# A change to a kernel

A Trainium2 kernel in raw Bass. Each change is traced through the code before it is run; then its result is given, and at the end why.

## The inputs

The reference program's inputs, by name, type and shape:

~~~text
L0_attn_hidden_states: float32 [4, 1024, 256]
L0_attn_Wq: float32 [256, 256]
L0_attn_bq: float32 [256]
L0_attn_Wk: float32 [256, 256]
L0_attn_bk: float32 [256]
L0_attn_Wv: float32 [256, 256]
L0_attn_bv: float32 [256]
L0_attn_Wo: float32 [256, 256]
L0_attn_bo: float32 [256]
L0_attn_emb_rel_k: float32 [1, 9, 16]
L0_attn_emb_rel_v: float32 [1, 9, 16]
L0_ffn_gate_w: float32 [256, 8]
L0_ffn_gate_b: float32 [8]
L0_ffn_w1: float32 [8, 256, 1024]
L0_ffn_w3: float32 [8, 256, 1024]
L0_ffn_w2: float32 [8, 1024, 256]
~~~

## The kernel

This version passes the check below. Parts that the changes do not touch are left out, as marked.

~~~python
import concourse.bass as bass
from concourse import mybir
from contextlib import ExitStack
F32 = mybir.dt.float32
BF16 = mybir.dt.bfloat16
ALU = mybir.AluOpType
ACT = mybir.ActivationFunctionType
AX = mybir.AxisListType
P = 128
NB, L, E = 4, 1024, 256
H, D = 16, 16
T = NB * L
NT = T // P
TB = L // P
KC = E // P
CH = 512
NC = T // CH
CT = CH // P
W = 4
NM = 2 * W + 1
HG = 4
NG = NB * H // HG
# ... lines 23 to 25 left out
BW = P + 2 * W
X = 8
F = 1024
FC = F // P
TS = 2 * P
NS = 2 * T // TS + X - 1
# ... lines 32 to 36 left out
def after(eng, sem, value):
    if not (isinstance(value, int) and value <= 0):
        eng.wait_ge(sem, value)
def scratch(nc):
    def dram(name, shape, dt):
        return nc.dram_tensor(name, shape, dt, kind="Internal").ap()
# ... lines 43 to 55 left out
        def sb(name, shape, dt=F32):
            return ctx.enter_context(nc.sbuf_tensor("a_" + name, shape, dt))
        def ps(name, shape, dt=F32):
            return ctx.enter_context(nc.psum_tensor("a_" + name, shape, dt))
        def sem(name):
            return ctx.enter_context(nc.semaphore("a_" + name))
# ... lines 62 to 70 left out
        xt = sb("xt", [P, CT, E])
# ... lines 72 to 79 left out
        part = [sb(f"part{i}", [P, 2 * KC, CH], BF16) for i in range(3)]
# ... lines 81 to 87 left out
        w_in, const_ok, x_in = sem("w_in"), sem("const_ok"), sem("x_in")
# ... lines 89 to 95 left out
        x_v = x.rearrange("(n i p) e -> n p i e", p=P, i=CT)
# ... lines 97 to 174 left out
                    def link(ins, k):
                        ins.then_inc(dchain, 1)
                        dve.wait_ge(dchain, n * STEPS + k)
# ... lines 178 to 270 left out
                            last = nc.tensor.transpose(pT[:, k, i * P:(i + 1) * P], xn[:, i, k * P:(k + 1) * P], c["ident"][:])
# ... lines 272 to 305 left out
def band_scores(nc, c, dr, band, bmax):
    with ExitStack() as ctx:
        def sb(name, shape, dt=F32):
            return ctx.enter_context(nc.sbuf_tensor("b_" + name, shape, dt))
        def sem(name):
            return ctx.enter_context(nc.semaphore("b_" + name))
        BUF = 2
        q = sb("q", [P, BUF, E])
        ks = sb("ks", [P, BUF, NM * E])
        prod = sb("prod", [P, BUF, NM, H, D])
        dot = sb("dot", [P, BUF, NM * H])
        q_in = [sem(f"q_in{i}") for i in range(BUF)]
        mul_ok, sum_ok, chain = sem("mul_ok"), sem("sum_ok"), sem("chain")
        q_v = dr["q"].rearrange("(n p) e -> n p e", p=P)
        def windows(n):
            v = dr["k"][0:T, :].rearrange("(n p) e -> n p e", p=P)[n]
            return bass.AP(v.tensor, v.offset, [[E, P], [1, NM * E]])
        with nc.Block() as block:
            @block.sync
            def _(sp):
                def load(t, u):
                    sp.dma_start(q[:, u, :], q_v[t]).then_inc(q_in[u], 16)
                    sp.dma_start(ks[:, u, :], windows(t)).then_inc(q_in[u], 16)
                for u in range(BUF):
                    load(u, u)
                with sp.Fori(0, NT // BUF - 1) as r:
                    for u in range(BUF):
                        sp.wait_ge(mul_ok, BUF * r + u + 1)
                        load(BUF * r + BUF + u, u)
            @block.gpsimd
            def _(pool):
                with pool.Fori(0, NT // BUF) as r:
                    for u in range(BUF):
                        pool.wait_ge(q_in[u], 32 * r + 32)
                        pool.wait_ge(sum_ok, BUF * r)
                        nc.gpsimd.tensor_tensor(
                            prod[:, u].rearrange("p m h d -> p m (h d)"), ks[:, u, :].rearrange("p (m e) -> p m e", m=NM),
                            q[:, u:u + 1, :].broadcast_to([P, NM, E]), ALU.mult).then_inc(mul_ok, 1)
# ... lines 344 to 356 left out
def attention(nc, c, dr, bmax, neg, oa, dst, zero_out):
# ... lines 358 to 360 left out
    with ExitStack() as ctx:
        def sb(name, shape, dt=F32):
            return ctx.enter_context(nc.sbuf_tensor("t_" + name, shape, dt))
        def ps(name, shape, dt=F32):
            return ctx.enter_context(nc.psum_tensor("t_" + name, shape, dt))
        def sem(name):
            return ctx.enter_context(nc.semaphore("t_" + name))
        def sems(name):
            return [sem(f"{name}{i}") for i in range(2)]
# ... lines 370 to 389 left out
        s1_ok, mx_ok, chain, mparts_ok, mt_ps_ok, mt_ok, m_in = (
            sem("s1_ok"), sem("mx_ok"), sem("chain"), sem("mparts_ok"), sem("mt_ps_ok"), sem("mt_ok"), sem("m_in"))
        s2_ok, exp_ok, pv_ok, ot_ok, otT_ok, oa_ok = (
            sem("s2_ok"), sem("exp_ok"), sem("pv_ok"), sem("ot_ok"), sem("otT_ok"), sem("oa_ok"))
# ... lines 394 to 403 left out
        with nc.Block() as block:
            @block.sync
            def _(sp):
                def load1(g, u):
                    for dst, src in ((q1, sq), (k1, sk)):
                        sp.dma_start(dst[0:ROWS, u], src[g]).then_inc(in1[u], 16)
                def load2(g, b, gg, u):
                    for dst, src in ((q2, sq), (k2, sk)):
                        sp.dma_start(dst[0:ROWS, u], src[g]).then_inc(in2[u], 16)
# ... lines 413 to 421 left out
                sp.dma_start(xn[:], dr["xn"].rearrange("(n p) e -> p n e", p=P)).then_inc(xn_in, 16)
                maximum(0, 0)
                load2(1, 0, 1, 1)
                def step(g, b2, g2, u, more1=True, more2=True):
                    if more1:
                        sp.wait_ge(s1_ok, XS * (g + 2))
                        load1(g + 3, 1 - u)
                    maximum(g + 1, 1 - u)
                    if more2:
                        sp.wait_ge(pv_ok, 2 * TB * (g + 1))
                        load2(g + 2, b2, g2, u)
# ... lines 433 to 445 left out
            def _(pool):
                for u in range(2):
                    nc.gpsimd.memset(k2[ROWS:ROWS + MROWS, u], 1.0).then_inc(ones_ok, 1)
                pool.wait_ge(zero_out, 16 * N_ZERO)
                pool.wait_ge(xn_in, 16)
                for t in range(NT):
                    for k in range(2):
                        nc.gpsimd.indirect_dma_start(
                            out=dr["xs"], out_offset=bass.IndirectOffsetOnAxis(ap=dst[:, t, k:k + 1], axis=0),
                            in_=xn[:, t, :], in_offset=None).then_inc(sent, 16)
                pool.wait_ge(sent, 32 * NT)
# ... lines 457 to 494 left out
                        last = nc.tensor.transpose(misc[:, i * P:(i + 1) * P], ot[:, i * P:(i + 1) * P], c["ident"][:])
# ... lines 496 to 537 left out
            def _(dve):
# ... lines 539 to 541 left out
                def maxima(b, v):
                    def link(ins, k):
                        ins.then_inc(chain, 1)
                        dve.wait_ge(chain, g * CHAIN + k)
                    g, u = NG // NB * b + v, v % 2
                    for n in range(XS):
                        dve.wait_ge(s1_ok, g * XS + n + 1)
                        nc.vector.reduce_max(mx[:, n // (2 * TB), n // 2 % TB, n % 2:n % 2 + 1],
                                             s1[:, turn(u, n, XS), :], AX.X).then_inc(mx_ok, 1)
# ... lines 551 to 556 left out
                    nc.vector.tensor_tensor(neg_v[:, b, v], mparts[:, 0], mparts[:, 1], ALU.add).then_inc(mparts_ok, 1)
# ... lines 558 to 568 left out
            def _(act):
                def copy_sums(g, half):
                    act.wait_ge(pv_ok, 2 * TB * g + TB * (half + 1))
                    after(act, otT_ok, 2 * g + half)
                    nc.scalar.copy(ot[:], po[:]).then_inc(ot_ok, 1)
                oa_v = oa[:].rearrange("p (b s i) (g h) v -> p b s g i h v", i=CT, s=2, h=HG)
                def keep_rows(b, v, half):
                    act.wait_ge(otT_ok, 2 * (NG // NB * b + v) + half + 1)
                    nc.scalar.copy(oa_v[:, b, half, v],
                                   misc[:].rearrange("p (i h v) -> p i h v", h=HG, v=VW)[:, :, :, 0:D + 1]).then_inc(oa_ok, 1)
                def exps(b, v, before=None):
                    g, u = NG // NB * b + v, v % 2
                    for n in range(XS):
                        k = n // HG
                        act.wait_ge(s2_ok, g * XS + n + 1)
                        if n % HG == 0:
                            after(act, pv_ok, freed(g, u, k, 2 * TB))
                        nc.scalar.activation(pr[:, turn(u, k, 2 * TB), n % HG], s2[:, turn(u, n, XS)], ACT.Exp).then_inc(exp_ok, 1)
                        if n == 3 and before:
                            copy_sums(g - 1, 1)
                        if n == 16 and before:
                            keep_rows(*before, 1)
                        if n == 36:
                            copy_sums(g, 0)
                        if n == 48:
                            keep_rows(b, v, 0)
                final = NG // NB - 1
                exps(0, 0)
                for v in range(1, final + 1):
                    exps(0, v, (0, v - 1))
                with act.Fori(1, NB) as b:
                    exps(b, 0, (b - 1, final))
                    for v in range(1, final + 1):
# ... lines 602 to 817 stand in the diff
        def sb(name, shape, dt=F32):
            return ctx.enter_context(nc.sbuf_tensor("r_" + name, shape, dt))
        def sem(name):
            return ctx.enter_context(nc.semaphore("r_" + name))
        KMAX = T // TS
        iota_e = sb("iota_e", [P, X])
        iota_k = sb("iota_k", [P, KMAX])
        iota_s = sb("iota_s", [1, NS])
        iota_i = sb("iota_i", [P, NS], I32)
        tri = sb("tri", [P, P], BF16)
# ... lines 828 to 831 left out
        first = sb("first", [P, 2, NT])
# ... lines 833 to 841 left out
        slots = sb("slots", [P, X])
# ... lines 843 to 845 left out
        pick = sb("pick", [P, 2, NT, X])
# ... lines 847 to 851 left out
        made, chain, gap_ok, eg_ok, chosen_ok, count_ok, dst_ok = (
            sem("made"), sem("chain"), sem("gap_ok"), sem("eg_ok"), sem("chosen_ok"), sem("count_ok"), sem("dst_ok"))
# ... lines 854 to 858 left out
        with nc.Block() as block:
            @block.sync
            def _(sp):
                sp.wait_ge(made, CONST)
                v = dr["xs"].rearrange("(z p r) e -> z p (r e)", p=P, r=6)
                for i in range(N_ZERO):
                    sp.dma_start(v[i], zero[:]).then_inc(zero_out, 16)
            @block.gpsimd
            def _(pool):
                count = [0]
                def then(ins):
                    count[0] += 1
                    ins.then_inc(made, 1)
# ... lines 872 to 882 left out
            def _(dve):
                count = [0]
                def then(ins):
                    count[0] += 1
                    ins.then_inc(chain, 1)
                    dve.wait_ge(chain, count[0])
# ... lines 889 to 901 left out
                nc.vector.tensor_tensor(chosen[:], hot[:, 0], hot[:, 1], ALU.add).then_inc(chosen_ok, 1)
# ... lines 903 to 910 left out
                a, step = 0, 1
                while step < NT:
                    then(nc.vector.tensor_copy(scan[:, 1 - a, 0:step, :], scan[:, a, 0:step, :]))
                    then(nc.vector.tensor_tensor(scan[:, 1 - a, step:, :], scan[:, a, step:, :], scan[:, a, 0:NT - step, :], ALU.add))
                    a, step = 1 - a, 2 * step
# ... lines 916 to 919 left out
                b, step = 0, 1
                while step < X:
                    then(nc.vector.tensor_copy(ends[:, 1 - b, 0:step], ends[:, b, 0:step]))
                    then(nc.vector.tensor_tensor(ends[:, 1 - b, step:], ends[:, b, step:], ends[:, b, 0:X - step], ALU.add))
                    b, step = 1 - b, 2 * step
# ... lines 925 to 928 left out
                then(nc.vector.tensor_tensor(place[:], place[:], over_n(start[:]), ALU.add))
                for k in range(2):
                    then(nc.vector.tensor_tensor(pick[:, k], hot[:, k], place[:], ALU.mult))
                    then(nc.vector.tensor_reduce(where[:, k, :], pick[:, k], AX.X, ALU.add))
                then(nc.vector.tensor_tensor(past[:], iota_s[:].rearrange("p (s o) -> p s o", o=1).broadcast_to([1, NS, X]),
                                             ends[0:1, b, :].rearrange("p (o e) -> p o e", o=1).broadcast_to([1, NS, X]), ALU.is_ge))
                then(nc.vector.tensor_reduce(tab[:], past[:], AX.X, ALU.add))
                then(nc.vector.tensor_scalar_min(tab[:], tab[:], float(X - 1)))
                then(nc.vector.tensor_copy(table[:], tab[:]))
                nc.vector.tensor_copy(dst[:], where[:].rearrange("p k n -> p n k")).then_inc(dst_ok, 1)
            @block.scalar
            def _(act):
                act.wait_ge(gap_ok, 1)
                nc.scalar.activation(eg[:], gap[:], ACT.Exp).then_inc(eg_ok, 1)
            @block.tensor
            def _(pe):
                pe.wait_ge(made, CONST)
# ... lines 946 to 952 stand in the diff
        def ps(name, shape, dt=F32):
            return ctx.enter_context(nc.psum_tensor("e_" + name, shape, dt))
        def sem(name):
            return ctx.enter_context(nc.semaphore("e_" + name))
        def sems(name):
# ... lines 958 to 964 stand in the diff
        xr = sb("xr", [P, 2, ST, E])
        xT = sb("xT", [P, 2, KC, TS])
# ... lines 967 to 973 stand in the diff
        xt_ps, xt_ok, a_ok, g_ok, h_ok, y_ps, y_ok = (
# ... lines 975 to 1025 stand in the diff
                                                    start=(k == 0), stop=(k == KC - 1))
                    last.then_inc(a_ok, 1)
                def outputs(s, u, f):
                    pe.wait_ge(h_ok, s * FC + f + 1)
                    if f == 0:
                        after(pe, y_ok, s)
                    for i in range(ST):
                        last = nc.tensor.matmul(py[:, i, 0:E], hT[:, u, f, i * P:(i + 1) * P], w2s[:, u, f, :],
# ... lines 1034 to 1042 stand in the diff
                        hidden(s, u, f)
                        if f >= LAG:
                            outputs(s, u, f - LAG)
                        elif not first:
# ... lines 1047 to 1086 stand in the diff
    with ExitStack() as ctx:
        def sb(name, shape, dt=F32):
            return ctx.enter_context(nc.sbuf_tensor("c_" + name, shape, dt))
        def sem(name):
            return ctx.enter_context(nc.semaphore("c_" + name))
        BUF = 4
        y = sb("y", [P, BUF, 2, E])
        half = sb("half", [P, BUF, E])
        o = sb("o", [P, BUF, E])
        y_in, part_ok, o_ok, o_out = (
            [sem(f"y_in{i}") for i in range(BUF)], sem("part_ok"), sem("o_ok"), [sem(f"o_out{i}") for i in range(BUF)])
        out_v = out.rearrange("(n p) e -> n p e", p=P)
        with nc.Block() as block:
            @block.gpsimd
            def _(pool):
                for t in range(NT):
                    u = t % BUF
                    after(pool, o_ok, t - BUF + 1)
                    for k in range(2):
                        nc.gpsimd.indirect_dma_start(
                            out=y[:, u, k, :], out_offset=None, in_=dr["ys"],
                            in_offset=bass.IndirectOffsetOnAxis(ap=dst[:, t, k:k + 1], axis=0)).then_inc(y_in[u], 16)
            @block.vector
            def _(dve):
                with dve.Fori(0, NT // BUF) as r:
                    for u in range(BUF):
# ... lines 1113 to 1115 left out
                        nc.vector.scalar_tensor_tensor(out=half[:, u, :], in0=y[:, u, 0, :], scalar=gates[:, t, 0:1],
                                                       in1=res[:, t, :], op0=ALU.mult, op1=ALU.add).then_inc(part_ok, 1)
                        dve.wait_ge(part_ok, t + 1)
                        nc.vector.scalar_tensor_tensor(out=o[:, u, :], in0=y[:, u, 1, :], scalar=gates[:, t, 1:2],
                                                       in1=half[:, u, :], op0=ALU.mult, op1=ALU.add).then_inc(o_ok, 1)
            @block.sync
            def _(sp):
                with sp.Fori(0, NT // BUF) as r:
                    for u in range(BUF):
                        t = BUF * r + u
                        sp.wait_ge(o_ok, t + 1)
                        sp.dma_start(out_v[t], o[:, u, :]).then_inc(o_out[u], 16)
                for u in range(BUF):
                    sp.wait_ge(o_out[u], 16 * NT // BUF)
def constants(nc, c):
    with ExitStack() as ctx:
        made = ctx.enter_context(nc.semaphore("const_made"))
        with nc.Block() as block:
            @block.gpsimd
            def _(pool):
                count = [0]
                def then(ins):
                    count[0] += 1
                    ins.then_inc(made, 1)
# ... lines 1140 to 1145 left out
                then(nc.gpsimd.affine_select(out=c["far"][:], in_=c["far"][:], compare_op=ALU.is_ge, fill=0.0, base=0,
                                             pattern=[[1, BW]], channel_multiplier=-1))
                then(nc.gpsimd.affine_select(out=c["far"][:], in_=c["far"][:], compare_op=ALU.is_ge, fill=0.0, base=2 * W,
                                             pattern=[[-1, BW]], channel_multiplier=1))
                then(nc.gpsimd.memset(c["edge"][:], 0.0))
                first = c["edge"][:].rearrange("p (b i) m -> p b i m", i=TB)[:, :, 0, :]
                final = c["edge"][:].rearrange("p (b i) m -> p b i m", i=TB)[:, :, TB - 1, :]
                then(nc.gpsimd.affine_select(out=first, in_=first, compare_op=ALU.is_ge, fill=FAR, base=-W,
                                             pattern=[[0, NB], [1, NM]], channel_multiplier=1))
                then(nc.gpsimd.affine_select(out=final, in_=final, compare_op=ALU.is_ge, fill=FAR, base=P - 1 + W,
                                             pattern=[[0, NB], [-1, NM]], channel_multiplier=-1))
def build(nc, x, Wq, bq, Wk, bk, Wv, bv, Wo, bo, rel_k, rel_v, gate_w, gate_b, w1, w3, w2, out, stages=9):
    with ExitStack() as ctx:
        def sb(name, shape, dt=F32):
            return ctx.enter_context(nc.sbuf_tensor(name, shape, dt))
        c = dict(ident=sb("ident", [P, P]), ident16=sb("ident16", [P, P], BF16), far=sb("far", [P, BW], BF16),
                 edge=sb("edge", [P, NT, NM]))
# ... lines 1163 to 1165 left out
        dr = scratch(nc)
        band = sb("band", [P, NT, NM, H])
        neg = sb("neg", [P, NT, H])
        oa = sb("oa", [P, NT, H, D + 1])
        dst = sb("dst", [P, NT, 2], mybir.dt.int32)
        gates = sb("gates", [P, NT, 2])
        table = sb("table", [1, NS], mybir.dt.int32)
        constants(nc, c)
        with ExitStack() as early:
            def sb_early(name, shape, dt=F32):
                return early.enter_context(nc.sbuf_tensor(name, shape, dt))
            bmax = sb_early("bmax", [P, NT, H])
            logits = sb_early("logits", [P, NT, X])
            norm_and_project(nc, c, dr, x, Wq, bq, Wk, bk, Wv, bv, rel_k, gate_w, gate_b, band, logits)
            if stages < 2: return
            zero = sb_early("zero", [P, 6 * E])
            zero_out = early.enter_context(nc.semaphore("zero_out"))
            route(nc, c, dr, logits, dst, gates, table, zero, zero_out)
            if stages == 2: return
# ... lines 1185 to 1197 stand in the diff
def kernel(**inputs):
    import numpy as _np
    import concourse.bacc as _bacc
    from concourse.bass_utils import run_bass_kernel_spmd as _run
    nc = _bacc.Bacc("TRN2", target_bir_lowering=False, num_devices=1)
    arrays, args = {}, []
    for name in _INS:
        a = _np.ascontiguousarray(inputs[name])
        arrays[f"in_{name}_dram"] = a
        args.append(nc.dram_tensor(f"in_{name}_dram", a.shape, mybir.dt.from_np(a.dtype), kind="ExternalInput").ap())
    args.append(nc.dram_tensor("out_0_dram", (NB, L, E), F32, kind="ExternalOutput").ap())
# ... lines 1209 to 1211 left out
~~~

## The check

Each version is built for the chip and then run in the instruction-level simulator with its race detector on. The run must end, and the outputs must be finite and agree with the reference within bounds. A version can fail by a data race, a semaphore race, a deadlock, NaN or inf, wrong values, a read of memory that it has not written, or a refusal by the build. The simulator fills memory that was never written with NaN and refuses most reads of bytes that still belong to an earlier tile.

## Change 1, to the kernel above

~~~diff
--- before.py
+++ after.py
@@ -602,216 +602,6 @@
                         exps(b, v, (b, v - 1))
                 copy_sums(NG - 1, 1)
                 keep_rows(NB - 1, final, 1)
-def finish(nc, c, dr, x, Wo, bo, rel_v, band, neg, oa, res):
-    with ExitStack() as ctx:
-        def sb(name, shape, dt=F32):
-            return ctx.enter_context(nc.sbuf_tensor("f_" + name, shape, dt))
-        def ps(name, shape, dt=F32):
-            return ctx.enter_context(nc.psum_tensor("f_" + name, shape, dt))
-        def sem(name):
-            return ctx.enter_context(nc.semaphore("f_" + name))
-        M0 = P // H
-        R1 = (NM - M0) * H
-        wo = sb("wo", [P, KC, E])
-        bob = sb("bob", [P, E])
-        rv = sb("rv", [P, 2, D])
-        pick = sb("pick", [P, H, M0])
-        hsel = sb("hsel", [P, H])
-        rvm = sb("rvm", [P, 2, H, D])
-        vs = sb("vs", [P, 2, NM, E])
-        xt = sb("xt", [P, 2, E])
-        bs = sb("bs", [P, 2, NM * H])
-        e = sb("e", [P, 2, NM * H])
-        prod = sb("prod", [P, 2, NM, E])
-        eT0 = sb("eT0", [P, 2, P])
-        eT1 = sb("eT1", [R1, 2, P])
-        es = sb("es", [P, H])
-        z = sb("z", [P, H])
-        rz = sb("rz", [P, H])
-        o1 = sb("o1", [P, E])
-        o2 = sb("o2", [P, E])
-        o3 = sb("o3", [P, E])
-        on = sb("on", [P, 2, E])
-        onT = sb("onT", [P, 2, KC, P])
-        y = sb("y", [P, E])
-        pe_t = ps("pe_t", [P, CH])
-        prv = ps("prv", [P, CH])
-        pon = ps("pon", [P, CH])
-        py = ps("py", [P, CH])
-        w_in, set_ok, v_in = sem("w_in"), sem("set_ok"), [sem(f"v_in{i}") for i in range(2)]
-        bs_ok, e_ok, prod_ok, et_ps_ok, et_ok, rv_ok = (
-            sem("bs_ok"), sem("e_ok"), sem("prod_ok"), sem("et_ps_ok"), sem("et_ok"), sem("rv_ok"))
-        chain, on_ok, on_ps_ok, ont_ok, y_ok, res_ok = (
-            sem("chain"), sem("on_ok"), sem("on_ps_ok"), sem("ont_ok"), sem("y_ok"), sem("res_ok"))
-        x_v = x.rearrange("(n p) e -> n p e", p=P)
-        def windows(n):
-            v = dr["v"][0:T, :].rearrange("(n p) e -> n p e", p=P)[n]
-            return bass.AP(v.tensor, v.offset, [[E, P], [1, NM * E]])
-        with nc.Block() as block:
-            @block.sync
-            def _(sp):
-                sp.dma_start(wo[:], Wo.rearrange("(k p) e -> p k e", p=P)).then_inc(w_in, 16)
-                sp.dma_start(bob[:], bo.rearrange("(o e) -> o e", o=1).broadcast_to([P, E])).then_inc(w_in, 16)
-                for m in range(NM):
-                    r = m % M0 * H
-                    sp.dma_start(rv[r:r + H, m // M0, :], rel_v[0, m:m + 1, :].broadcast_to([H, D])).then_inc(w_in, 16)
-                def load(t, u):
-                    sp.dma_start(vs[:, u].rearrange("p m e -> p (m e)"), windows(t)).then_inc(v_in[u], 16)
-                    sp.dma_start(xt[:, u, :], x_v[t]).then_inc(v_in[u], 16)
-                load(0, 0)
-                load(1, 1)
-                with sp.Fori(0, NT // 2 - 1) as r:
-                    for u in range(2):
-                        sp.wait_ge(res_ok, 2 * r + u + 1)
-                        load(2 * r + 2 + u, u)
-            @block.gpsimd
-            def _(pool):
-                nc.gpsimd.memset(pick[:], 0.0).then_inc(set_ok, 1)
-                pool.wait_ge(set_ok, 1)
-                nc.gpsimd.affine_select(out=pick[:], in_=pick[:], compare_op=ALU.not_equal, fill=1.0, base=0,
-                                        pattern=[[-1, H], [-H, M0]], channel_multiplier=1).then_inc(set_ok, 1)
-                with pool.Fori(0, NT // 2) as r:
-                    for u in range(2):
-                        t = 2 * r + u
-                        pool.wait_ge(e_ok, t + 1)
-                        pool.wait_ge(v_in[u], 32 * r + 32)
-                        pool.wait_ge(on_ok, 2 * r)
-                        nc.gpsimd.tensor_tensor(
-                            prod[:, u].rearrange("p m (h d) -> p (m h) d", d=D),
-                            vs[:, u].rearrange("p m (h d) -> p (m h) d", d=D),
-                            e[:, u, :].rearrange("p (q o) -> p q o", o=1).broadcast_to([P, NM * H, D]),
-                            ALU.mult).then_inc(prod_ok, 1)
-            @block.vector
-            def _(dve):
-                dve.wait_ge(set_ok, 2)
-                nc.vector.tensor_reduce(hsel[:], pick[:], AX.X, ALU.add).then_inc(chain, 1)
-                dve.wait_ge(chain, 1)
-                dve.wait_ge(w_in, 16 * (2 + NM))
-                for k, rows in ((0, P), (1, R1)):
-                    last = nc.vector.tensor_tensor(
-                        rvm[0:rows, k], rv[0:rows, k, :].rearrange("p (o d) -> p o d", o=1).broadcast_to([rows, H, D]),
-                        hsel[0:rows, :].rearrange("p (h o) -> p h o", o=1).broadcast_to([rows, H, D]), ALU.mult)
-                last.then_inc(chain, 1)
-                BASE, STEPS = 2, 6
-                def shifted(t, u):
-                    nc.vector.tensor_tensor(bs[:, u, :].rearrange("p (m h) -> p m h", h=H), band[:, t],
-                                            neg[:, t].rearrange("p (o h) -> p o h", o=1).broadcast_to([P, NM, H]), ALU.add).then_inc(bs_ok, 1)
-                def rows(t, u, r):
-                    def link(ins, k):
-                        ins.then_inc(chain, 1)
-                        dve.wait_ge(chain, t * STEPS + BASE + k)
-                    dve.wait_ge(prod_ok, t + 1)
-                    nc.vector.tensor_reduce(es[:], e[:, u, :].rearrange("p (m h) -> p h m", h=H), AX.X, ALU.add).then_inc(chain, 1)
-                    nc.vector.tensor_reduce(o1[:], prod[:, u].rearrange("p m e -> p e m"), AX.X, ALU.add).then_inc(chain, 1)
-                    dve.wait_ge(chain, t * STEPS + BASE + 2)
-                    nc.vector.tensor_tensor(z[:], es[:], oa[:, t, :, D], ALU.add).then_inc(chain, 1)
-                    nc.vector.tensor_tensor(o2[:].rearrange("p (h d) -> p h d", d=D), o1[:].rearrange("p (h d) -> p h d", d=D),
-                                            oa[:, t, :, 0:D], ALU.add).then_inc(chain, 1)
-                    dve.wait_ge(chain, t * STEPS + BASE + 4)
-                    nc.vector.reciprocal(rz[:], z[:]).then_inc(chain, 1)
-                    dve.wait_ge(rv_ok, t + 1)
-                    nc.vector.tensor_tensor(o3[:], o2[:], prv[:, 0:E], ALU.add).then_inc(chain, 1)
-                    dve.wait_ge(chain, t * STEPS + BASE + 6)
-                    nc.vector.tensor_tensor(on[:, u, :].rearrange("p (h d) -> p h d", d=D),
-                                            o3[:].rearrange("p (h d) -> p h d", d=D),
-                                            rz[:].rearrange("p (h o) -> p h o", o=1).broadcast_to([P, H, D]),
-                                            ALU.mult).then_inc(on_ok, 1)
-                def result(t, u):
-                    dve.wait_ge(y_ok, t + 1)
-                    nc.vector.tensor_tensor(y[:], py[:, 0:E], xt[:, u, :], ALU.add).then_inc(yc, 1)
-                    dve.wait_ge(yc, t + 1)
-                    nc.vector.tensor_tensor(res[:, t, :], y[:], bob[:], ALU.add).then_inc(res_ok, 1)
-                yc = sem("yc")
-                shifted(0, 0)
-                shifted(1, 1)
-                rows(0, 0, 0)
-                with dve.Fori(0, NT // 2 - 1) as r:
-                    shifted(2 * r + 2, 0)
-                    rows(2 * r + 1, 1, r)
-                    result(2 * r, 0)
-                    shifted(2 * r + 3, 1)
-                    rows(2 * r + 2, 0, r)
-                    result(2 * r + 1, 1)
-                rows(NT - 1, 1, 0)
-                result(NT - 2, 0)
-                result(NT - 1, 1)
-            @block.scalar
-            def _(act):
-                def exps(t, u):
-                    act.wait_ge(bs_ok, t + 1)
-                    nc.scalar.activation(e[:, u, :], bs[:, u, :], ACT.Exp).then_inc(e_ok, 1)
-                def columns(t, u):
-                    act.wait_ge(et_ps_ok, t + 1)
-                    nc.scalar.copy(eT0[:, u, :], pe_t[:, 0:P])
-                    nc.scalar.copy(eT1[:, u, :], pe_t[0:R1, P:2 * P]).then_inc(et_ok, 1)
-                def normed(t, u):
-                    act.wait_ge(on_ps_ok, t + 1)
-                    nc.scalar.copy(onT[:, u], pon[:, 0:E].rearrange("p (k t) -> p k t", k=KC)).then_inc(ont_ok, 1)
-                exps(0, 0)
-                columns(0, 0)
-                exps(1, 1)
-                with act.Fori(0, NT // 2 - 1) as r:
-                    columns(2 * r + 1, 1)
-                    normed(2 * r, 0)
-                    exps(2 * r + 2, 0)
-                    columns(2 * r + 2, 0)
-                    normed(2 * r + 1, 1)
-                    exps(2 * r + 3, 1)
-                columns(NT - 1, 1)
-                normed(NT - 2, 0)
-                normed(NT - 1, 1)
-            @block.tensor
-            def _(pe):
-                def columns(t, u):
-                    pe.wait_ge(e_ok, t + 1)
-                    after(pe, et_ok, t)
-                    nc.tensor.transpose(pe_t[:, 0:P], e[:, u, 0:P], c["ident"][:])
-                    nc.tensor.transpose(pe_t[0:R1, P:2 * P], e[:, u, P:P + R1], c["ident"][:]).then_inc(et_ps_ok, 1)
-                def relative(t, u):
-                    pe.wait_ge(et_ok, t + 1)
-                    after(pe, on_ok, t)
-                    nc.tensor.matmul(prv[:, 0:E], eT0[:, u, :], rvm[:, 0].rearrange("p h d -> p (h d)"), start=True, stop=False)
-                    nc.tensor.matmul(prv[:, 0:E], eT1[:, u, :], rvm[0:R1, 1].rearrange("p h d -> p (h d)"),
-                                     start=False, stop=True).then_inc(rv_ok, 1)
-                def project(t, u):
-                    pe.wait_ge(on_ok, t + 1)
-                    after(pe, ont_ok, t)
-                    for k in range(KC):
-                        last = nc.tensor.transpose(pon[:, k * P:(k + 1) * P], on[:, u, k * P:(k + 1) * P], c["ident"][:])
-                    last.then_inc(on_ps_ok, 1)
-                def output(t, u):
-                    pe.wait_ge(ont_ok, t + 1)
-                    after(pe, res_ok, t)
-                    for k in range(KC):
-                        last = nc.tensor.matmul(py[:, 0:E], onT[:, u, k, :], wo[:, k, :], start=(k == 0), stop=(k == KC - 1))
-                    last.then_inc(y_ok, 1)
-                pe.wait_ge(w_in, 16 * (2 + NM))
-                pe.wait_ge(chain, 2)
-                columns(0, 0)
-                relative(0, 0)
-                with pe.Fori(0, NT // 2 - 1) as r:
-                    columns(2 * r + 1, 1)
-                    project(2 * r, 0)
-                    relative(2 * r + 1, 1)
-                    output(2 * r, 0)
-                    columns(2 * r + 2, 0)
-                    project(2 * r + 1, 1)
-                    relative(2 * r + 2, 0)
-                    output(2 * r + 1, 1)
-                columns(NT - 1, 1)
-                project(NT - 2, 0)
-                relative(NT - 1, 1)
-                output(NT - 2, 0)
-                project(NT - 1, 1)
-                output(NT - 1, 1)
-def store(nc, res, out):
-    with ExitStack() as ctx:
-        stored = ctx.enter_context(nc.semaphore("stored"))
-        with nc.Block() as block:
-            @block.sync
-            def _(sp):
-                sp.dma_start(out.rearrange("(n p) e -> p n e", p=P), res[:]).then_inc(stored, 16)
-                sp.wait_ge(stored, 16)
 def route(nc, c, dr, logits, dst, gates, table, zero, zero_out):
     I32 = mybir.dt.int32
     with ExitStack() as ctx:
@@ -946,7 +736,7 @@
                 pe.wait_ge(chosen_ok, 1)
                 nc.tensor.matmul(pc[:], tri[:], chosen[:].rearrange("p n e -> p (n e)"), start=True, stop=True)
                 nc.tensor.matmul(pt[:], ones[:], chosen[:].rearrange("p n e -> p (n e)"), start=True, stop=True).then_inc(count_ok, 1)
-def experts(nc, c, dr, w1, w3, w2, table):
+def finish_and_experts(nc, c, dr, x, Wo, bo, rel_v, band, neg, oa, w1, w3, w2, table):
     with ExitStack() as ctx:
         def sb(name, shape, dt=F32):
             return ctx.enter_context(nc.sbuf_tensor("e_" + name, shape, dt))
@@ -958,7 +748,7 @@
             return [sem(f"{name}{i}") for i in range(2)]
         ST = TS // P
         LAG = 2
-        PA = 4
+        PA = 3
         w1s = sb("w1s", [P, 2, KC, F])
         w3s = sb("w3s", [P, 2, KC, F])
         w2s = sb("w2s", [P, 2, FC, E])
@@ -967,7 +757,7 @@
         sg = sb("sg", [P, 2, TS])
         hT = sb("hT", [P, 2, FC, TS])
         y = sb("y", [P, 2, ST, E])
-        px = ps("px", [P, 2, KC, TS])
+        px = ps("px", [P, KC, TS])
         pa = ps("pa", [P, PA, 2, TS])
         py = ps("py", [P, ST, CH])
         w_in, x_in, y_out = sems("w_in"), sems("x_in"), sems("y_out")
@@ -975,51 +765,142 @@
             sem("xt_ps"), sem("xt_ok"), sem("a_ok"), sem("g_ok"), sem("h_ok"), sem("y_ps"), sem("y_ok"))
         xs = dr["xs"].rearrange("(s i p) e -> s p i e", p=P, i=ST)
         ys = dr["ys"].rearrange("(s i p) e -> s p i e", p=P, i=ST)
+        M0 = P // H
+        R1 = (NM - M0) * H
+        TSLOTS = NT // 2
+        HF = FC // 2
+        wo = sb("wo", [P, KC, E])
+        bob = sb("bob", [P, E])
+        rv = sb("rv", [P, 2, D])
+        pick = sb("pick", [P, H, M0])
+        hsel = sb("hsel", [P, H])
+        rvm = sb("rvm", [P, 2, H, D])
+        vs = sb("vs", [P, 2, NM, E])
+        xt = sb("xt", [P, 2, E])
+        xb = sb("xb", [P, 2, E])
+        bs = sb("bs", [P, 2, NM * H])
+        e = sb("e", [P, 2, 2, NM * H])
+        prod = sb("prod", [P, 2, NM, E])
+        eT0 = sb("eT0", [P, 2, P])
+        eT1 = sb("eT1", [R1, 2, P])
+        es = sb("es", [P, H])
+        z = sb("z", [P, H])
+        rz = sb("rz", [P, H])
+        o1 = sb("o1", [P, E])
+        o2 = sb("o2", [P, E])
+        o3 = sb("o3", [P, E])
+        on = sb("on", [P, 2, E])
+        onT = sb("onT", [P, 2, KC, P])
+        pcol = ps("pcol", [P, 2, E])
+        prow = ps("prow", [P, 2, E])
+        c_in, set_ok, v_in = sem("c_in"), sem("set_ok"), sems("v_in")
+        bs_ok, e_ok, prod_ok, et_ps_ok, et_ok, rv_ok = (
+            sem("bs_ok"), sem("e_ok"), sem("prod_ok"), sem("et_ps_ok"), sem("et_ok"), sem("rv_ok"))
+        chain, on_ok, on_ps_ok, ont_ok, att_ok, res_ok = (
+            sem("chain"), sem("on_ok"), sem("on_ps_ok"), sem("ont_ok"), sem("att_ok"), sem("res_ok"))
+        x_v = x.rearrange("(n p) e -> n p e", p=P)
+        res = oa[:].rearrange("p n h v -> p n (h v)")[:, :, 0:E]
+        def windows(n):
+            v = dr["v"][0:T, :].rearrange("(n p) e -> n p e", p=P)[n]
+            return bass.AP(v.tensor, v.offset, [[E, P], [1, NM * E]])
         def slots(eng, body):
-            body(0, 0, 0, first=True)
-            with eng.Fori(0, (NS - 3) // 2) as r:
+            for s in (0, 1, 2):
+                body(s, s % 2, s // 2)
+            with eng.Fori(1, TSLOTS // 2 - 1) as r:
                 body(2 * r + 1, 1, r)
                 body(2 * r + 2, 0, r + 1)
-            body(NS - 2, 1, (NS - 2) // 2)
-            body(NS - 1, 0, (NS - 1) // 2, final=True)
+            for s in (TSLOTS - 1, TSLOTS):
+                body(s, s % 2, s // 2)
+            with eng.Fori(TSLOTS // 2, (NS - 3) // 2) as r:
+                body(2 * r + 1, 1, r, tiles=False)
+                body(2 * r + 2, 0, r + 1, tiles=False)
+            for s in (NS - 2, NS - 1):
+                body(s, s % 2, s // 2, tiles=False)
+        def stages(f, s, tiles, table):
+            if tiles:
+                j = f // HF
+                for stage, behind in table.get(f % HF, ()):
+                    t = 2 * s + j - behind
+                    if not isinstance(t, int) or 0 <= t < NT:
+                        stage(t, (j - behind) % 2)
         with nc.Block() as block:
             @block.sync
             def _(sp):
                 def load(s, u):
-                    e = sp.value_load(table[0:1, bass.ds(s, 1)], min_val=0, max_val=X - 1)
+                    ex = sp.value_load(table[0:1, bass.ds(s, 1)], min_val=0, max_val=X - 1)
                     sp.dma_start(xr[:, u], xs[s]).then_inc(x_in[u], 16)
-                    sp.dma_start(w1s[:, u], w1[e].rearrange("(k p) f -> p k f", p=P)).then_inc(w_in[u], 16)
-                    sp.dma_start(w3s[:, u], w3[e].rearrange("(k p) f -> p k f", p=P)).then_inc(w_in[u], 16)
-                    sp.dma_start(w2s[:, u], w2[e].rearrange("(k p) f -> p k f", p=P)).then_inc(w_in[u], 16)
-                def step(s, u):
-                    sp.wait_ge(y_ps, s + 1)
-                    load(s + 2, u)
+                    sp.dma_start(w1s[:, u], w1[ex].rearrange("(k p) f -> p k f", p=P)).then_inc(w_in[u], 16)
+                    sp.dma_start(w3s[:, u], w3[ex].rearrange("(k p) f -> p k f", p=P)).then_inc(w_in[u], 16)
+                    sp.dma_start(w2s[:, u], w2[ex].rearrange("(k p) f -> p k f", p=P)).then_inc(w_in[u], 16)
+                def load_tile(t, u):
+                    sp.dma_start(vs[:, u].rearrange("p m e -> p (m e)"), windows(t)).then_inc(v_in[u], 16)
+                    sp.dma_start(xt[:, u, :], x_v[t]).then_inc(v_in[u], 16)
+                def slot(s, u, k, tiles=True):
+                    if not isinstance(s, int) or 0 < s < NS - 1:
+                        sp.wait_ge(y_ps, s)
+                        load(s + 1, 1 - u)
+                    if tiles and not (isinstance(s, int) and s >= TSLOTS - 1):
+                        for i in range(2):
+                            sp.wait_ge(prod_ok, 2 * s + i + 1)
+                            load_tile(2 * s + 2 + i, i)
                 load(0, 0)
+                load_tile(0, 0)
+                load_tile(1, 1)
+                sp.dma_start(wo[:], Wo.rearrange("(k p) e -> p k e", p=P)).then_inc(c_in, 16)
+                sp.dma_start(bob[:], bo.rearrange("(o e) -> o e", o=1).broadcast_to([P, E])).then_inc(c_in, 16)
+                for m in range(NM):
+                    r = m % M0 * H
+                    sp.dma_start(rv[r:r + H, m // M0, :], rel_v[0, m:m + 1, :].broadcast_to([H, D])).then_inc(c_in, 16)
                 load(1, 1)
-                with sp.Fori(0, (NS - 2) // 2) as r:
-                    step(2 * r, 0)
-                    step(2 * r + 1, 1)
-                for s in range((NS - 2) // 2 * 2, NS - 2):
-                    step(s, s % 2)
+                slots(sp, slot)
             @block.gpsimd
             def _(pool):
-                def put(s, u, k, first=False, final=False):
+                def put(s, u, k):
                     pool.wait_ge(y_ok, s + 1)
                     pool.dma_start(ys[s], y[:, u]).then_inc(y_out[u], 16)
-                slots(pool, put)
+                def products(t, u, su, k):
+                    pool.wait_ge(v_in[u], 32 * (k + 1))
+                    if u == 0:
+                        after(pool, res_ok, t - 1)
+                    else:
+                        after(pool, res_ok, t - 2 + 1)
+                    nc.gpsimd.tensor_tensor(xb[:, u, :], xt[:, u, :], bob[:], ALU.add)
+                    after(pool, on_ok, t - 1)
+                    nc.gpsimd.tensor_tensor(
+                        prod[:, u].rearrange("p m (h d) -> p (m h) d", d=D),
+                        vs[:, u].rearrange("p m (h d) -> p (m h) d", d=D),
+                        e[:, su, u, :].rearrange("p (q o) -> p q o", o=1).broadcast_to([P, NM * H, D]),
+                        ALU.mult).then_inc(prod_ok, 1)
+                def slot(s, u, k, tiles=True):
+                    tiles = tiles and not (isinstance(s, int) and s >= TSLOTS)
+                    if tiles:
+                        pool.wait_ge(e_ok, s + 1)
+                        products(2 * s, 0, u, s)
+                    if not isinstance(s, int) or s > 0:
+                        put(s - 1, 1 - u, k)
+                    if tiles:
+                        products(2 * s + 1, 1, u, s)
+                nc.gpsimd.memset(pick[:], 0.0).then_inc(set_ok, 1)
+                pool.wait_ge(set_ok, 1)
+                nc.gpsimd.affine_select(out=pick[:], in_=pick[:], compare_op=ALU.not_equal, fill=1.0, base=0,
+                                        pattern=[[-1, H], [-H, M0]], channel_multiplier=1).then_inc(set_ok, 1)
+                pool.wait_ge(c_in, 16 * (2 + NM))
+                slots(pool, slot)
+                put(NS - 1, (NS - 1) % 2, 0)
                 pool.wait_ge(y_out[0], 16 * ((NS + 1) // 2))
                 pool.wait_ge(y_out[1], 16 * (NS // 2))
             @block.tensor
             def _(pe):
                 def columns(s, u, k):
                     pe.wait_ge(x_in[u], 16 * (k + 1))
-                    after(pe, xt_ok, s - 1)
+                    after(pe, xt_ok, s)
                     for j in range(KC):
                         for i in range(ST):
-                            last = nc.tensor.transpose(px[:, u, j, i * P:(i + 1) * P], xr[:, u, i, j * P:(j + 1) * P], c["ident"][:])
+                            last = nc.tensor.transpose(px[:, j, i * P:(i + 1) * P], xr[:, u, i, j * P:(j + 1) * P], c["ident"][:])
                     last.then_inc(xt_ps, 1)
                 def hidden(s, u, f):
-                    after(pe, h_ok, s * FC + f - PA + 1)
+                    before = f - PA if f >= PA else max(g for g in range(FC) if g % PA == f % PA) - FC
+                    after(pe, h_ok, s * FC + before + 1)
                     for j, w in enumerate((w1s, w3s)):
                         for k in range(KC):
                             last = nc.tensor.matmul(pa[:, f % PA, j, :], w[:, u, k, f * P:(f + 1) * P], xT[:, u, k, :],
@@ -1034,9 +915,33 @@
                                                 start=(f == 0), stop=(f == FC - 1))
                     if f == FC - 1:
                         last.then_inc(y_ps, 1)
-                def slot(s, u, k, first=False, final=False):
+                def exp_columns(t, j, s, u):
+                    pe.wait_ge(e_ok, s + 1)
+                    after(pe, et_ok, t)
+                    nc.tensor.transpose(pcol[:, 0, 0:P], e[:, u, j, 0:P], c["ident"][:])
+                    nc.tensor.transpose(pcol[0:R1, 0, P:2 * P], e[:, u, j, P:P + R1], c["ident"][:]).then_inc(et_ps_ok, 1)
+                def relative(t, j):
+                    pe.wait_ge(et_ok, t + 1)
+                    after(pe, on_ok, t)
+                    nc.tensor.matmul(prow[:, 0, :], eT0[:, j, :], rvm[:, 0].rearrange("p h d -> p (h d)"), start=True, stop=False)
+                    nc.tensor.matmul(prow[:, 0, :], eT1[:, j, :], rvm[0:R1, 1].rearrange("p h d -> p (h d)"),
+                                     start=False, stop=True).then_inc(rv_ok, 1)
+                def row_columns(t, j):
+                    pe.wait_ge(on_ok, t + 1)
+                    after(pe, ont_ok, t)
+                    for k in range(KC):
+                        last = nc.tensor.transpose(pcol[:, 1, k * P:(k + 1) * P], on[:, j, k * P:(k + 1) * P], c["ident"][:])
+                    last.then_inc(on_ps_ok, 1)
+                def project(t, j):
+                    pe.wait_ge(ont_ok, t + 1)
+                    after(pe, res_ok, t)
+                    for k in range(KC):
+                        last = nc.tensor.matmul(prow[:, 1, :], onT[:, j, k, :], wo[:, k, :], start=(k == 0), stop=(k == KC - 1))
+                    last.then_inc(att_ok, 1)
+                def slot(s, u, k, tiles=True):
+                    first, final = isinstance(s, int) and s == 0, isinstance(s, int) and s == NS - 1
                     if first:
-                        columns(s, u, k)
+                        columns(0, 0, 0)
                     pe.wait_ge(xt_ok, s + 1)
                     pe.wait_ge(w_in[u], 48 * (k + 1))
                     for f in range(FC):
@@ -1047,40 +952,114 @@
                             outputs(s - 1, 1 - u, FC - LAG + f)
                         if f == FC - 3 and not final:
                             columns(s + 1, 1 - u, k + u)
+                        stages(f, s, tiles, {0: [(relative, 1), (row_columns, 2)],
+                                             1: [(lambda t, j: exp_columns(t, j, s, u), 0)],
+                                             2: [(project, 2)]})
                     if final:
                         for f in range(FC - LAG, FC):
                             outputs(s, u, f)
+                pe.wait_ge(c_in, 16 * (2 + NM))
+                pe.wait_ge(chain, 2)
                 slots(pe, slot)
             @block.scalar
             def _(act):
                 def keep_columns(s, u):
                     act.wait_ge(xt_ps, s + 1)
-                    nc.scalar.copy(xT[:, u], px[:, u]).then_inc(xt_ok, 1)
+                    nc.scalar.copy(xT[:, u], px[:]).then_inc(xt_ok, 1)
                 def keep_outputs(s, u, k):
                     act.wait_ge(y_ps, s + 1)
-                    act.wait_ge(y_out[u], 16 * k)
+                    after(act, y_out[u], 16 * k)
                     nc.scalar.copy(y[:, u], py[:, :, 0:E]).then_inc(y_ok, 1)
-                def slot(s, u, k, first=False, final=False):
+                def exps(s, u):
+                    act.wait_ge(bs_ok, s + 1)
+                    nc.scalar.activation(e[:, u], bs[:], ACT.Exp).then_inc(e_ok, 1)
+                def keep_exp_columns(t, j):
+                    act.wait_ge(et_ps_ok, t + 1)
+                    nc.scalar.copy(eT0[:, j, :], pcol[:, 0, 0:P])
+                    nc.scalar.copy(eT1[:, j, :], pcol[0:R1, 0, P:2 * P]).then_inc(et_ok, 1)
+                def keep_row_columns(t, j):
+                    act.wait_ge(on_ps_ok, t + 1)
+                    nc.scalar.copy(onT[:, j], pcol[:, 1, :].rearrange("p (k t) -> p k t", k=KC)).then_inc(ont_ok, 1)
+                def slot(s, u, k, tiles=True):
+                    first, final = isinstance(s, int) and s == 0, isinstance(s, int) and s == NS - 1
                     if first:
-                        keep_columns(s, u)
+                        keep_columns(0, 0)
                     for f in range(FC):
                         act.wait_ge(a_ok, s * FC + f + 1)
                         after(act, h_ok, s * FC + f - 1)
                         nc.scalar.activation(sg[:, f % 2, :], pa[:, f % PA, 0, :], ACT.Silu).then_inc(g_ok, 1)
+                        if f == 0 and tiles and not (isinstance(s, int) and s >= TSLOTS):
+                            exps(s, u)
                         if f == LAG - 1 and not first:
                             keep_outputs(s - 1, 1 - u, k if u else k - 1)
                         if f == FC - 2 and not final:
                             keep_columns(s + 1, 1 - u)
+                        stages(f, s, tiles, {1: [(keep_row_columns, 2)], 2: [(keep_exp_columns, 0)]})
                     if final:
                         keep_outputs(s, u, k)
                 slots(act, slot)
             @block.vector
             def _(dve):
-                def slot(s, u, k, first=False, final=False):
+                BASE, STEPS = 2, 7
+                def shifted(s):
+                    after(dve, e_ok, s)
+                    for i in range(2):
+                        last = nc.vector.tensor_tensor(
+                            bs[:, i, :].rearrange("p (m h) -> p m h", h=H), band[:, 2 * s + i],
+                            neg[:, 2 * s + i].rearrange("p (o h) -> p o h", o=1).broadcast_to([P, NM, H]), ALU.add)
+                    last.then_inc(bs_ok, 1)
+                def link(ins):
+                    ins.then_inc(chain, 1)
+                def linked(t, k):
+                    dve.wait_ge(chain, t * STEPS + BASE + k)
+                def totals(t, j, u):
+                    dve.wait_ge(prod_ok, t + 1)
+                    link(nc.vector.tensor_reduce(es[:], e[:, u, j, :].rearrange("p (m h) -> p h m", h=H), AX.X, ALU.add))
+                    linked(t, 1)
+                    link(nc.vector.tensor_tensor(z[:], es[:], oa[:, t, :, D], ALU.add))
+                    linked(t, 2)
+                    link(nc.vector.reciprocal(rz[:], z[:]))
+                def window_sum(t, j, part):
+                    cols = slice(part * P, (part + 1) * P)
+                    link(nc.vector.tensor_reduce(o1[:, cols], prod[:, j, :, cols].rearrange("p m e -> p e m"), AX.X, ALU.add))
+                def rows(t, j):
+                    linked(t, 5)
+                    link(nc.vector.tensor_tensor(o2[:].rearrange("p (h d) -> p h d", d=D), o1[:].rearrange("p (h d) -> p h d", d=D),
+                                                 oa[:, t, :, 0:D], ALU.add))
+                    dve.wait_ge(rv_ok, t + 1)
+                    linked(t, 6)
+                    link(nc.vector.tensor_tensor(o3[:], o2[:], prow[:, 0, :], ALU.add))
+                    linked(t, 7)
+                    after(dve, on_ps_ok, t - 1)
+                    nc.vector.tensor_tensor(on[:, j, :].rearrange("p (h d) -> p h d", d=D),
+                                            o3[:].rearrange("p (h d) -> p h d", d=D),
+                                            rz[:].rearrange("p (h o) -> p h o", o=1).broadcast_to([P, H, D]),
+                                            ALU.mult).then_inc(on_ok, 1)
+                def result(t, j):
+                    dve.wait_ge(att_ok, t + 1)
+                    nc.vector.tensor_tensor(res[:, t, :], prow[:, 1, :], xb[:, j, :], ALU.add).then_inc(res_ok, 1)
+                def slot(s, u, k, tiles=True):
                     after(dve, y_ps, s - 1)
                     for f in range(FC):
                         dve.wait_ge(g_ok, s * FC + f + 1)
                         nc.vector.tensor_tensor(hT[:, u, f, :], sg[:, f % 2, :], pa[:, f % PA, 1, :], ALU.mult).then_inc(h_ok, 1)
+                        stages(f, s, tiles, {
+                            0: [(lambda t, j: totals(t, j, u if j == 0 else 1 - u), 1)],
+                            1: [(lambda t, j: window_sum(t, j, 0), 1)],
+                            2: [(lambda t, j: window_sum(t, j, 1), 1)],
+                            3: [(rows, 1), (result, 2)]})
+                        if f == FC - 1 and tiles and not (isinstance(s, int) and s >= TSLOTS - 1):
+                            shifted(s + 1)
+                dve.wait_ge(set_ok, 2)
+                nc.vector.tensor_reduce(hsel[:], pick[:], AX.X, ALU.add).then_inc(chain, 1)
+                dve.wait_ge(chain, 1)
+                dve.wait_ge(c_in, 16 * (2 + NM))
+                for k, rows_in in ((0, P), (1, R1)):
+                    last = nc.vector.tensor_tensor(
+                        rvm[0:rows_in, k], rv[0:rows_in, k, :].rearrange("p (o d) -> p o d", o=1).broadcast_to([rows_in, H, D]),
+                        hsel[0:rows_in, :].rearrange("p (h o) -> p h o", o=1).broadcast_to([rows_in, H, D]), ALU.mult)
+                last.then_inc(chain, 1)
+                shifted(0)
                 slots(dve, slot)
 def combine(nc, c, dr, dst, gates, res, out):
     I32 = mybir.dt.int32
@@ -1185,13 +1164,8 @@
             band_scores(nc, c, dr, band, bmax)
             attention(nc, c, dr, bmax, neg, oa, dst, zero_out)
             if stages < 4: return
-        res = sb("res", [P, NT, E])
-        finish(nc, c, dr, x, Wo, bo, rel_v, band, neg, oa, res)
-        if stages < 5:
-            store(nc, res, out)
-            return
-        experts(nc, c, dr, w1, w3, w2, table)
-        combine(nc, c, dr, dst, gates, res, out)
+        finish_and_experts(nc, c, dr, x, Wo, bo, rel_v, band, neg, oa, w1, w3, w2, table)
+        combine(nc, c, dr, dst, gates, oa[:].rearrange("p n h v -> p n (h v)")[:, :, 0:E], out)
 _INS = ['L0_attn_hidden_states', 'L0_attn_Wq', 'L0_attn_bq', 'L0_attn_Wk', 'L0_attn_bk', 'L0_attn_Wv', 'L0_attn_bv',
         'L0_attn_Wo', 'L0_attn_bo', 'L0_attn_emb_rel_k', 'L0_attn_emb_rel_v', 'L0_ffn_gate_w', 'L0_ffn_gate_b',
         'L0_ffn_w1', 'L0_ffn_w3', 'L0_ffn_w2']
~~~

### Trace

1. The hunks, in order.
- Hunk 1 removes `finish` and `store`, with all `f_` buffers, four PSUM tensors and their waits.
- Hunk 2 renames `experts` to `finish_and_experts`.
- Hunk 3 sets `PA` from 4 to 3.
- Hunk 4 shrinks `px` to `[P, KC, TS]`, a single buffer.
- Hunk 5 adds the finish buffers, PSUM `pcol` and `prow` (`[P, 2, E]` each), the semaphores `c_in` to `res_ok`, `res` as a view of `oa`, new `slots` and `stages`, a new SP loader, Pool `products`, and new waits in `columns` and `hidden`.
- Hunk 6 adds the PE stages `exp_columns`, `relative`, `row_columns`, `project`.
- Hunk 7 schedules those stages and adds ACT and DVE stages.
- Hunk 8 drops the `res` tensor and passes the `oa` view to `combine`.

2. Constants: NT = 32, TSLOTS = 16, NS = 32 + 7 = 39, FC = 8, HF = 4, R1 = (9 − 8)·16 = 16. `slots` runs s = 0, 1, 2; r = 1..6 gives 3..14; then 15, 16; r = 8..17 gives 17..36; then 37, 38. Every slot is visited once, with k = s // 2.

3. PSUM space. `px` is 512 fp32, one bank. `pa` is 3·2·256·4 = 6144 bytes, three banks. `py` is two banks, `pcol` one, `prow` one. The total is 16384 bytes, exactly eight banks, and every tensor is a whole number of banks. It fits, if the enclosing scope holds no PSUM tensor; lines 1163 to 1165 are left out.

4. SBUF space per partition, in bytes. Outer: `band` 18432, `neg` 2048, `oa` 34816, `ident` 512, `ident16` 256, `far` 272, `edge` 1152, `dst` 256, `gates` 256, `table` 156: 58156. Experts: three weights 49152, `xr` 4096, `xT` 4096, `sg` 2048, `hT` 16384, `y` 4096: 79872. New: `wo` 2048, `bob` 1024, `rv` 128, `pick` 512, `hsel` 64, `rvm` 2048, `vs` 18432, `xt` 2048, `xb` 2048, `bs` 1152, `e` 2304, `prod` 18432, `eT0` 1024, `eT1` 1024, `es`/`z`/`rz` 192, `o1`..`o3` 3072, `on` 2048, `onT` 2048: 59648. The sum is 197676, about 193 KiB against about 208 KiB usable. It fits.

5. `px` and `pa`. `columns(s+1)` waits `xt_ok >= s+1`, the copy of slot s out of `px`. In `hidden`, f = 0 gives before = 6 − 8, so it waits `h_ok >= 8s − 1`, the previous f = 6 on bank 0. f = 1 waits 8s (f = 7, bank 1), f = 2 waits 8s − 2 (f = 5, bank 2). Each matches the last user of that bank.

6. Stage timing. With h = 2s + j, PE at f%4 = 0 runs `relative(h−1)` and then `row_columns(h−2)`; at 1 `exp_columns(h)`; at 2 `project(h−2)`. ACT at 1 runs `keep_row_columns(h−2)`, at 2 `keep_exp_columns(h)`. DVE at 0 runs `totals(h−1)`, at 1 and 2 `window_sum(h−1)`, at 3 `rows(h−1)` and `result(h−2)`. `chain` gains 3 + 2 + 2 = 7 per tile, equal to STEPS, after a base of 2.

7. `xb` on Pool. `products` issues `nc.gpsimd.tensor_tensor(xb[:, u, :], xt[:, u, :], bob[:], ALU.add)` with no `then_inc`. Only the following `prod` multiply increments `prod_ok`. Two other engines depend on that add. SP waits `prod_ok >= 2s+i+1` and then overwrites `xt[:, i]` in `load_tile`; DVE reads `xb[:, j]` in `result`, ordered only through `prod_ok` in `totals`. Does the increment of the second instruction cover the first? The Trainium skill, "GPSIMD Engine Reference", states that each core starts the next instruction once it finishes its own share of the previous one, and that completion needs all eight cores. So `prod_ok` follows every core's share of the add. The reuse of `xb[:, u]` waits `res_ok >= t − 1`, that is `result(t−2)`. This closes.

8. The bank of `pcol`. Both halves lie in one 2 KiB bank: `pcol[:, 0]` holds exp columns, `pcol[:, 1]` row columns. In the removed `finish`, `pe_t` and `pon` were separate banks. The Trainium skill, "PSUM — Partial Sum Buffer", states that two engines on one bank × quadrant collide even at disjoint columns. Take s = 1, half h = 2. At f = 0 PE runs `row_columns(0)`, writing `pcol[:, 1]` and raising `on_ps_ok` to 1. At f = 1 PE runs `hidden(1, 1, 1)`, `outputs`, then `exp_columns(2)`, which waits `e_ok >= 2` and `et_ok >= 2` and writes `pcol[:, 0]` on all 128 partitions. At its own f = 1 ACT runs Silu and then `keep_row_columns(0)`, reading `pcol[:, 1, :]`. Is the PE write ordered with that read? `exp_columns` has no wait on `ont_ok`. `e_ok >= 2` comes from ACT's f = 0 of this slot, `et_ok >= 2` from f = 6 of slot 0, and `outputs(0, 1-u, 7)` waits on `h_ok >= 8`; all precede the read. The read waits only `on_ps_ok >= 1` and, through Silu, `a_ok` of f = 1. Nothing orders the two, and both follow `hidden` of f = 1 closely. The same pair recurs at every half up to h = 31.

9. The bank of `prow`. `project(h−2)` at f%4 = 2 writes `prow[:, 1]` after `ont_ok` and `res_ok >= h−2`. DVE `rows(h−1)` reads `prow[:, 0]` at f%4 = 3, waiting `rv_ok` and `g_ok` of that f. That `g_ok` follows `a_ok` of `hidden` at f%4 = 3, issued after `project`; matmuls complete in program order (the Trainium skill, "TensorE: Matmul & The Clock Gate"). This pair is ordered. Next, `relative(h)` at the following f%4 = 0 writes `prow[:, 0]` after `on_ok >= h`, raised by `rows(h−1)`. DVE's very next instruction, `result(h−2)`, reads `prow[:, 1]`. `relative` has no wait on `res_ok`, and `hidden` there waits only an older `h_ok`. For h = 2, `relative(2)` at f = 4 of slot 1 and `result(0)` are both released by `on_ok` reaching 2. A second unordered same-bank pair.

10. `res` over `oa`. `result(t)` writes elements 0..255 of tile t's 272; `totals(t)` and `rows(t)` read that tile one half earlier, with `linked` waits after each read. `combine` reads the same view under the name `oa`, written by `attention`. Closed.

11. Remaining reads. `rv[0:16, 1]` is written for m = 8 only and read with `rows_in = R1`. `e[:, u]` is overwritten by `exps(s)` after `bs_ok >= s+1`, which follows `totals(2s−3)` and its `prod_ok` wait on DVE. `bs` reuse waits `e_ok >= s`. `vs` reload waits the product that read it.

12. Deadlock. Pool `products(2s+1)` needs `res_ok >= 2s`, from DVE f = 7 of slot s, which needs only `prod_ok >= 2s+1`. SP's `load(s+1)` waits `y_ps >= s` from PE f = 1 of slot s, before `columns(s+1)` at f = 5. `put(s−1)` sits before `products(2s+1)` and needs `y_ok` from ACT f = 1. No cycle appears. `w_in[u]` and `v_in[u]` are waited at full counts per slot.

13. Forecast. Space, counts and SBUF orderings hold. The unordered pairs of steps 8 and 9 put a PE write and an ACT or DVE read into one PSUM bank, first in slot 1 at f = 1 on `pcol`. A bank conflict is expected to stop the run as a data race; a pass would require a detector that compares only bytes.

Verdict before the run: it fails with a data race (chance of passing: 17 in 100).

### Result

The version failed with a data race.

~~~text
PsumBankConflict: PSUM bank conflict (core 0): Activation READ(e_pcol) and the earlier PE WRITE(e_pcol) both use PSUM bank 6, partitions 0-31, and nothing orders them: the earlier instruction is PE instruction #5022 and engine Activation is only synchronized with PE instructions through #5020.
Prior Instruction I-14374 :  PE Matmult out=[dt.float32@e_pcol_set+128:[[512, 16], [1, 128]]] in=[dt.float32@ident_set:[[128, 128], [1, 128]], dt.float32@e_e_set+416:[[576, 128], [1, 16]]] start_tensor_calc=True stop_tensor_calc=True is_transpose=True tile_size=(128, 32) tile_position=(0, 0)  update:S[e_et_ps_ok]++1
Current Instruction I-16111 : ACT TensorCopy wait:S[e_on_ps_ok]>=1 out=[dt.float32@e_onT_set:[[512, 128], [1, 256]]] in=[dt.float32@e_pcol_set+256:[[512, 128], [1, 256]]]  update:S[e_ont_ok]++1
~~~

## Trying a fix

Step 8 found it: PE #5022 is the second transpose of `exp_columns(2)`, and the Activation read of `e_pcol` is `keep_row_columns(0)`, both in bank 6. `exp_columns` must wait on `ont_ok`; step 9's twin on `prow` needs a `res_ok` wait in `relative`.

~~~diff
--- before.py
+++ after.py
@@ -919,4 +919,5 @@
                     pe.wait_ge(e_ok, s + 1)
                     after(pe, et_ok, t)
+                    after(pe, ont_ok, t - 1)
                     nc.tensor.transpose(pcol[:, 0, 0:P], e[:, u, j, 0:P], c["ident"][:])
                     nc.tensor.transpose(pcol[0:R1, 0, P:2 * P], e[:, u, j, P:P + R1], c["ident"][:]).then_inc(et_ps_ok, 1)
@@ -924,4 +925,5 @@
                     pe.wait_ge(et_ok, t + 1)
                     after(pe, on_ok, t)
+                    after(pe, res_ok, t - 1)
                     nc.tensor.matmul(prow[:, 0, :], eT0[:, j, :], rvm[:, 0].rearrange("p h d -> p (h d)"), start=True, stop=False)
                     nc.tensor.matmul(prow[:, 0, :], eT1[:, j, :], rvm[0:R1, 1].rearrange("p h d -> p (h d)"),
~~~

`keep_row_columns(t-2)` and `result(t-2)` each bring their count to t − 1, so both reads end before PE writes the bank. Their producers, `row_columns(t-2)` and `project(t-2)`, precede the new waits in PE order, as do the `hidden` calls they need, so no cycle is expected. The opposite orders already hold through `et_ok` and `res_ok`. PSUM stays at eight banks. The remaining risk is a later fault that this stop hid, perhaps in a left-out line. Chance of passing: 84 in 100.

The patched version passed the check.

The pass shows that with the two waits the reported conflict is gone, that they cause no deadlock, and that the check finds no later fault. The reported pair is ordered by the `ont_ok` wait. The pass does not show that the `res_ok` wait in `relative` is needed, because no run tested it alone; the patched version was not run on a chip. The patch cures the fault and gives up the overlap of `exp_columns` with ACT's row-column copy and of `relative` with DVE's `result`; the merged pipeline and the shared banks stay.

## Why change 1 failed

The rule comes from the message and from the page cited in step 8: two engines on one bank and quadrant need an order even at disjoint columns. On hardware an overlap of the two can raise the collision error and give the reader wrong data. Before the change, `pe_t` and `pon` were separate tensors of one full bank each, as were `prv` and `py`, so waits on each tensor's own columns sufficed.

The trace in hindsight. Step 8 decided it, with bank, slot and instruction pair as forecast.

Step 8 is false in "The read waits only `on_ps_ok >= 1` and, through Silu, `a_ok` of f = 1": at f = 1 ACT runs `keep_outputs(0)` between Silu and the read, and it waits `y_ps >= 1`. That count comes from the last matmul of `outputs`, issued before the transposes of `exp_columns(2)`, so the pair stays unordered. Step 9 is false in "both released by `on_ok` reaching 2": `result(0)` waits `att_ok >= 1` and follows `rows(1)` in DVE's queue; the pair is unordered all the same. Step 10 is false in its last reason: `combine` receives the view as `res`, and the bytes that it reads were last written by `result`, not by `attention`. In step 12, `res_ok >= 2s` does come from `result(2s−1)` at f = 7 of slot s, but "needs only `prod_ok >= 2s+1`" is false: DVE also waits there on `g_ok`, `rv_ok` and `att_ok`.

The result settles step 13's doubt: between two engines in PSUM the detector works by bank and quadrant, not only by bytes. Step 9's `prow` conflict was never reported, since the failing run stopped first at `pcol`; the patched version orders it. Step 3 rested on left-out lines; the build accepted the PSUM total.

To carry over. When a change packs two PSUM tensors into one 2 KiB bank, check that any two accesses by different engines (PE, ACT, DVE) to that bank in a common 32-partition quadrant are ordered, even where their columns are disjoint.
